# A change to a kernel

A Trainium2 kernel in raw Bass for eight cores. Each change is traced through the code before it is run; then its result is given, and at the end why.

## The inputs

From the reference program:

~~~python
kernel_name = 'mk_macaron_d1_jaxref_r4_b54d39'
_drawn_inputs = setup_inputs
def setup_inputs(seed: int=0):
    np.random.seed(seed)
    _w = jnp.asarray
    def _L0_attn_setup():
        import jax, jax.numpy as jnp
        import numpy as np
        D_MODEL = 256
        NUM_HEADS = 16
        D_K = D_MODEL // NUM_HEADS
        THETA = 10000.0
        NEG_INF = -1000000000.0
        def _rope(x, positions):
            half = D_K // 2
            inv_freq = 1.0 / THETA ** (jnp.arange(0, D_K, 2, dtype=jnp.float32) / D_K)
            angles = positions.astype(jnp.float32)[:, None] * inv_freq
            cos, sin = (jnp.cos(angles), jnp.sin(angles))
            xe = x[..., 0::2]
            xo = x[..., 1::2]
            re = xe * cos - xo * sin
            ro = xe * sin + xo * cos
            return jnp.stack([re, ro], axis=-1).reshape(x.shape).astype(x.dtype)
        key = jax.random.key(seed)
        ks = jax.random.split(key, 5)
        sigma = np.sqrt(2.0 / (D_MODEL + D_MODEL))
        x = jax.random.normal(ks[0], (2, 512, D_MODEL), dtype=jnp.float32)
        mk = lambda k: (sigma * jax.random.normal(k, (D_MODEL, D_MODEL))).astype(jnp.float32)
        return {'x': x, 'Wq': mk(ks[1]), 'bq': jnp.zeros((D_MODEL,), jnp.float32), 'Wk': mk(ks[2]), 'bk': jnp.zeros((D_MODEL,), jnp.float32), 'Wv': mk(ks[3]), 'bv': jnp.zeros((D_MODEL,), jnp.float32), 'Wo': mk(ks[4]), 'bo': jnp.zeros((D_MODEL,), jnp.float32), 'token_positions': jnp.arange(512, dtype=jnp.int64) if jax.config.jax_enable_x64 else jnp.arange(512, dtype=jnp.int32)}
    _L0_attn_in = _L0_attn_setup()
    def _L0_ffn_setup():
        import jax, jax.numpy as jnp
        import numpy as np
        TOP_K = 2
        key = jax.random.key(seed)
        k1, k2, k3 = jax.random.split(key, 3)
        B, S, H, E = (4, 512, 256, 8)
        hidden_states = jax.random.normal(k1, (B, S, H), dtype=jnp.float32)
        Wg = jax.random.normal(k2, (H, E), dtype=jnp.float32) * H ** (-0.5)
        We = jax.random.normal(k3, (E, H, H), dtype=jnp.float32) * H ** (-0.5)
        be = jnp.zeros((E, H), dtype=jnp.float32)
        return {'hidden_states': hidden_states, 'Wg': Wg, 'We': We, 'be': be}
    _L0_ffn_in = _L0_ffn_setup()
    _d = {'L0_attn_x': _L0_attn_in['x'], 'L0_attn_Wq': _L0_attn_in['Wq'], 'L0_attn_bq': _L0_attn_in['bq'], 'L0_attn_Wk': _L0_attn_in['Wk'], 'L0_attn_bk': _L0_attn_in['bk'], 'L0_attn_Wv': _L0_attn_in['Wv'], 'L0_attn_bv': _L0_attn_in['bv'], 'L0_attn_Wo': _L0_attn_in['Wo'], 'L0_attn_bo': _L0_attn_in['bo'], 'L0_attn_token_positions': _L0_attn_in['token_positions'], 'L0_ffn_Wg': _L0_ffn_in['Wg'], 'L0_ffn_We': _L0_ffn_in['We'], 'L0_ffn_be': _L0_ffn_in['be']}
    _x0 = _d['L0_attn_x']
    _d['L0_attn_x'] = jax.random.normal(jax.random.fold_in(jax.random.key(seed), 1), (16, 1024, 256), dtype=_x0.dtype)
    del _x0
    return _d
def setup_inputs(seed=0):
    import zlib
    import numpy as np
    out = dict(_drawn_inputs(seed))
    spreads = {'L0_attn_bq': (0.0, 0.314),
     'L0_attn_bk': (0.0, 0.393),
     'L0_attn_bv': (0.0, 0.1),
     'L0_attn_bo': (0.0, 0.1),
     'L0_ffn_be': (0.0, 0.1)}
    factors = {}
    for name, (base, spread) in spreads.items():
        noise = np.random.default_rng([zlib.crc32(name.encode()), seed]).standard_normal(out[name].shape)
        drawn = base * np.exp(spread * noise) if base else spread * noise
        out[name] = jnp.asarray(drawn.astype(out[name].dtype))
    for name, factor in factors.items():
        out[name] = (out[name] * factor).astype(out[name].dtype)
    return out
~~~

## The kernel

This version passes the check below. Parts that the changes do not touch are left out, as marked.

~~~python
from contextlib import ExitStack
import numpy as np
import concourse.bass as bass
from concourse import mybir
F32 = mybir.dt.float32
FR = mybir.dt.float32r
U32 = mybir.dt.uint32
ALU = mybir.AluOpType
ACT = mybir.ActivationFunctionType
P = 128
CORES = 8
BATCHES = 16
B, S, D = BATCHES // CORES, 1024, 256
H, DK, E = 16, 16, 8
KC = D // P
UNIT = 512
TILES = UNIT // P
UNITS = B * S // UNIT
HG = 4
GROUPS = H // HG
ALL_GROUPS = B * GROUPS
KT = S // P
MT = HG * KT
EPS = 1e-5
THETA = 10000.0
MASKED = -1e30
# ... lines 27 to 33 stand in the diff
    __getattr__ = dict.__getitem__
    __setattr__ = dict.__setitem__
class Chain:
    def __init__(self, eng, sem):
        self.eng, self.sem, self.k = eng, sem, 0
    def done(self, ins):
        ins.then_inc(self.sem, 1)
        self.k += 1
    def wait(self):
        self.eng.wait_ge(self.sem, self.k)
class Arena:
    def __init__(self, nc, start):
        self.nc, self.at = nc, start
    def take(self, name, shape, dt=F32):
        size = int(np.prod(shape[1:])) * 4
        tensor = self.nc.alloc_sbuf_tensor_at(name, shape, dt, offset=self.at)
        self.at += -(-size // 32) * 32
        return tensor
def rows(ap, unit):
    return ap[:, bass.ds(unit * TILES, TILES), :]
def exists(unit):
    return 0 <= unit < UNITS
LAG = 2
SLOTS = 4
BANKS = 4
HALF = MT // 2
QT = KT // 2
def max_items():
    halves = [[(j, qt, head) for qt in range(QT) for head in range(HG)] for j in range(2)]
# ... lines 63 to 68 stand in the diff
    return head, j * QT + qt
def max_column(item):
    j, qt, head = item
    return j * HALF + (head % 2 * PAIRS + head // 2) * QT + qt
def max_count(item):
    return [i for i in ITEMS if turned_half(i) is None].index(item) + 1
def turned_half(item):
    return {"turn0": 0, "turn1": 1}.get(item)
def chunks(item):
    return 1 if turned_half(item) is not None or tile_place(item)[1] < QT else 2
def max_ring():
    ring, pos = {}, 0
    for item in ITEMS:
        size = 1 if turned_half(item) is None and chunks(item) == 1 else 2
        ring[item] = (pos, size)
        pos += size
    assert all(p % size == 0 for p, size in ring.values())
    return ring, pos
def score_plan():
    return [(j, kt, max(0, kt - 4 * j) * P, kt >= 4 * j) for j in range(2) for kt in range(4 * j + 4)]
LAST = ("sswsmswosmmsssmswsssmwwsssssssssw"
        "ossswsswsssssswsswssssssswsssssssw")
def front_order(plan):
    done = len(ITEMS) - CARRY
    work = {"s": [("score", r, (h, h)) for r in range(len(plan)) for h in range(HG)],
            "w": [("weigh", (r - LAG) % len(plan), 0) for r in range(len(plan))],
            "o": [("sums", 1, 1), ("sums", 0, 0)],
# ... lines 96 to 109 stand in the diff
            due = (r * HG + place + 1) * len(pieces) // scores
            member = None
# ... lines 112 to 119 stand in the diff
            if place == 1:
                order.append(("weigh", (r - LAG) % len(plan), 0))
# ... lines 122 to 128 stand in the diff
N_STAGES = {"attend0": 0, "turn0": 0, "turn1": 6, "turn2": 7, "turn3": 9, "attend1": 10, "attend2": 13,
            "attend3": 16, "turn_a": 21, "a_hi": 25, "bias": 28, "proj": 32, "a_lo": 42, "rs": 49, "x2": 52,
            "norm": 66}
V_STAGES = {"turn": 7, "hi": 14, "lo": 15, "router": 16, "logits": 19, "gates": 28, "first0": 30, "top": 34,
            "logits_out": 41, "acc": 46, "gap": 48, "bias": 48, "gates_out": 50, "first1": 50}
N_START, V_START = (23, 75), (83,)
class Kernel:
    def __init__(self, nc, ctx, args):
        self.nc, self.ctx = nc, ctx
        (self.x, self.Wq, self.bq, self.Wk, self.bk, self.Wv, self.bv, self.Wo, self.bo,
         self.Wg, self.We, self.be, self.cos, self.sin, self.out) = args
        tiled = lambda ap: ap.rearrange("(n p) d -> p n d", p=P)
        scratch = lambda name, shape: nc.dram_tensor(name, shape, F32, kind="Internal").ap()
        self.x_v = tiled(self.x.rearrange("b s d -> (b s) d"))
        self.out_v = tiled(self.out.rearrange("b s d -> (b s) d"))
        self.x1_v, self.v_v = tiled(scratch("x1", (B * S, D))), tiled(scratch("v", (B * S, D)))
        self.qs = scratch("q_split", (B, 2, DK, 2, H, S // 2))
        self.ks = scratch("k_split", (B, 2, DK, H, S))
        self.os = scratch("o_sums", (B, GROUPS, HG, DK + 1, S))
        self.place()
        self.w, self.a, self.b, self.c = self.weights(), self.phase_a(), self.phase_b(), self.phase_c()
    def sem(self, name):
        return self.ctx.enter_context(self.nc.semaphore(name))
    def sems(self, tag, names):
        return State(**{n: self.sem(f"{n}_{tag}") for n in names.split()})
    def place(self):
        nc = self.nc
        m = self.mem = State()
        a = m.a = State()
        c = m.c = State()
        token_tiles = lambda arena, name: arena.take(name, [P, TILES, D])
        turned_parts = lambda arena, name: [arena.take(f"{name}{k}", [P, KC, UNIT], FR) for k in range(2)]
        square = lambda arena, name: [arena.take(f"{name}{k}", [P, KC, D], FR) for k in range(2)]
        keep = Arena(nc, -(-nc.sbuf_base // 32) * 32)
        m.ident = keep.take("ident", [P, P])
        m.We = [keep.take(f"We{k}", [P, KC, E * D], FR) for k in range(2)]
        m.Wg = [keep.take(f"Wg{k}", [P, KC, P], FR) for k in range(2)]
        m.be = keep.take("be", [P, TILES, D], FR)
        m.Wo = square(keep, "Wo")
        m.iota, m.nhalf = keep.take("iota", [P, E]), keep.take("nhalf", [P, TILES])
        m.iota_int = keep.take("iota_int", [P, E], mybir.dt.int32)
        m.bo, m.bv, m.bqk = keep.take("bo", [P, D]), keep.take("bv", [P, D]), keep.take("bqk", [P, 2, 2])
        m.lT = keep.take("lT", [P, P])
        m.m8, m.i8 = keep.take("m8", [P, TILES, 8]), keep.take("i8", [P, TILES, 8], U32)
# ... lines 173 to 185 left out
        m.Q, m.K = [], []
        def operands(arena):
            for _ in range(2):
                m.Q.append(arena.take(f"Qop{len(m.Q)}", [P, 2, PAIRS, S // 2], FR))
                m.K.append(arena.take(f"Kop{len(m.K)}", [P, PAIRS, S], FR))
        at, b, c0 = (Arena(nc, keep.at) for _ in range(3))
# ... lines 192 to 197 left out
        at, b = Arena(nc, b.at), Arena(nc, b.at)
# ... lines 199 to 203 left out
        at, b, c0 = Arena(nc, at.at), Arena(nc, at.at), Arena(nc, at.at)
# ... lines 205 to 216 left out
        at, b = Arena(nc, at.at), Arena(nc, at.at)
        a.odd.append(token_tiles(at, "odda1"))
        a.acc.append(token_tiles(at, "acca1"))
        m.V1 = [b.take(f"V1{g}", [P, KT, HG, 2 * DK]) for g in range(2)]
        assert at.at == b.at
        at, b = Arena(nc, at.at), Arena(nc, at.at)
# ... lines 223 to 232 left out
        m.W = [b.take(f"W{n}", [P, HG, 512]) for n in range(SLOTS)]
# ... lines 234 to 260 left out
    def sp_spread_bias(self, sp):
        m, w = self.mem, self.w
        sp.wait_ge(w.small_ready, 1)
        for i in range(TILES):
            for n, part in enumerate((0, 0, 1)):
                row = 32 * i + E * n
                sp.dma_start(m.be[row:row + E, i, :].bitcast(F32),
                             m.be_parts[part][:].bitcast(F32)).then_inc(w.bias_spread, 16)
    def pool_constants(self, pool):
# ... lines 270 to 272 left out
        pool.affine_select(out=m.ident[:], in_=m.ident[:], compare_op=ALU.not_equal, fill=1.0,
# ... lines 274 to 303 left out
    def dve_small(self, dve):
        m, w = self.mem, self.w
        own = Chain(dve, w.own)
        def split(hi, lo, src):
            own.done(dve.tensor_copy(hi, src))
            own.wait()
            own.done(dve.tensor_tensor(lo, src, hi.bitcast(F32), ALU.subtract))
# ... lines 311 to 315 left out
        own.wait()
        dve.drain().then_inc(w.small_ready, 1)
# ... lines 318 to 335 left out
    def dve_moments(self, dve, own, src, ln, i):
        own.done(dve.bn_stats(ln.st[:, i, :], src[:, i, :]))
    def dve_mv(self, dve, own, ln, n):
        own.wait()
        for i in range(TILES):
            own.done(dve.bn_aggr(ln.mv[:, i, :], ln.st[:, i, :]))
        own.wait()
        if n > 0:
            dve.wait_ge(ln.rs_ready, n)
        own.done(dve.tensor_scalar(ln.ve[:], ln.mv[:, :, 1], EPS, None, ALU.add))
        dve.tensor_scalar(ln.nm[:], ln.mv[:, :, 0], -1.0, None, ALU.mult).then_inc(ln.mv_ready, 1)
    def pool_rs(self, pool, ln, own, n):
# ... lines 348 to 350 left out
        own.done(pool.tensor_tensor(ln.rs[:], ln.ve[:], self.mem.nhalf[:], ALU.pow))
        own.wait()
# ... lines 353 to 367 left out
    def turn(self, pe, s, src, bank, pair, signal):
# ... lines 369 to 382 left out
    def pe_experts(self, pe, s, u, i, half):
        m = self.mem
        tile = u * TILES + i
        for c in (2 * half, 2 * half + 1):
            if tile == 0 and s is self.a:
# ... lines 388 to 392 left out
    def pe_turn_unit(self, pe, s, v):
        for pair in range(2):
# ... lines 395 to 397 left out
            self.turn(pe, s, s.ln.xn, pair, pair, s.turned)
# ... lines 399 to 426 left out
    def dve_router(self, dve, s, own, v):
# ... lines 428 to 430 left out
        for i in range(TILES):
            own.done(dve.max(m.m8[:, i, :], L[:, i, 0:E]))
        own.wait()
        for i in range(TILES):
            own.done(dve.max_index(m.i8[:, i, :], m.m8[:, i, :], L[:, i, 0:E]))
        dve.tensor_tensor(m.d[:], m.m8[:, :, 1], m.m8[:, :, 0], ALU.subtract).then_inc(s.gap_ready, 1)
        own.wait()
        own.done(dve.tensor_copy(m.top[:], m.i8[:, :, 0:2]))
        dve.wait_ge(s.e2_ready, v + 1)
        own.done(dve.tensor_scalar(m.den[:], m.e2[:], 2.0, 2.0, ALU.mult, ALU.add))
        own.wait()
        own.done(dve.reciprocal(m.g[:, :, 0], m.den[:]))
        own.wait()
        own.done(dve.tensor_tensor(m.g[:, :, 1], m.e2[:], m.g[:, :, 0], ALU.mult))
        wide = [P, TILES, 2, E]
        own.done(dve.tensor_tensor(m.hot[:], m.iota[:].unsqueeze(1).unsqueeze(1).to_broadcast(wide),
                                   m.top[:].unsqueeze(3).to_broadcast(wide), ALU.is_equal))
        own.wait()
        own.done(dve.tensor_tensor(m.G[:], m.hot[:], m.g[:].unsqueeze(3).to_broadcast(wide), ALU.mult))
        own.wait()
        gates = m.gates[v % 2]
        own.done(dve.tensor_tensor(gates[:], m.G[:, :, 0, :], m.G[:, :, 1, :], ALU.add))
        own.wait()
        own.done(dve.tensor_copy(m.Gh[:], gates[:]))
        own.wait()
        own.done(dve.tensor_copy(m.Gw[:, :, 0:E], m.Gh[:].bitcast(F32)))
        own.done(dve.tensor_copy(m.Gw[:, :, 2 * E:3 * E], m.Gh[:].bitcast(F32)))
# ... lines 458 to 484 left out
    def dve_combine(self, dve, s, own, u, i, half):
# ... lines 486 to 490 left out
        for c in (2 * half, 2 * half + 1):
            if c:
                own.wait()
            dve.wait_ge(s.experts, tile * 4 + c + 1)
            own.done(dve.scalar_tensor_tensor(out=acc, in0=s.psE[:, c, 0:D], scalar=gates[:, i, 2 * c:2 * c + 1],
# ... lines 496 to 499 left out
            else:
                dve.wait_ge(s.combined, tile * 4 + c)
                ins = dve.scalar_tensor_tensor(out=odd, in0=s.psE[:, c, D:2 * D], scalar=gate, in1=odd,
# ... lines 503 to 531 left out
        at = bass.ds(p % 2 * UNIT, UNIT)
# ... lines 533 to 561 left out
    def pe_tail(self, pe):
        m, s, w = self.mem, self.a, self.w
        def turn(p):
            for pair in range(2):
# ... lines 566 to 568 left out
                self.turn(pe, s, s.ln2.xn, 2 + pair, pair, s.turned2)
# ... lines 570 to 590 left out
        return {"turn": turn, "project_q": lambda p: project(p, 0), "project_k": lambda p: project(p, 1),
                "project_v": project_v}
    def pe_step_a(self, pe, u):
# ... lines 594 to 618 left out
        if exists(p):
            tail["turn"](p)
# ... lines 621 to 711 left out
    def rotate(self, eng, own, t, p, signal):
        m, s = self.mem, self.a
        at = slice(p % 2 * UNIT, (p % 2 + 1) * UNIT)
# ... lines 715 to 717 left out
        for e in range(2):
            own.done(eng.tensor_tensor(m.prod[t][0][:], m.raw[t][0][:], (m.cos, m.sin)[e][:, at], ALU.mult))
            own.done(eng.tensor_tensor(m.prod[t][1][:], m.raw[t][1][:], (m.sin, m.cos)[e][:, at], ALU.mult))
            own.wait()
# ... lines 722 to 757 left out
    def dve_tail(self, dve, own):
        m, s = self.mem, self.a
        def stats(p):
            for i in range(TILES):
                dve.wait_ge(s.summed, TILES * p + i + 1)
                self.dve_moments(dve, own, s.acc[p % 2], s.ln2, i)
            self.dve_mv(dve, own, s.ln2, p)
        def lo(p):
            for pair in range(2):
                dve.wait_ge(s.hi2, 2 * p + pair + 1)
                a = slice(pair * 2 * P, (pair + 1) * 2 * P)
                dve.tensor_tensor(m.x2T[1][:, :, a], self.turned_view(s, 2 + pair),
                                  m.x2T[0][:, :, a].bitcast(F32), ALU.subtract).then_inc(s.lo2, 1)
        return {"stats": stats, "lo": lo, "rotate_q": lambda p: self.rotate(dve, own, 0, p, s.rot_q),
                "lo_q": lambda p: self.split_lo(dve, 0, p)}
    def dve_step_a(self, dve, own, u):
        m, s, tail = self.mem, self.a, self.dve_tail(dve, own)
# ... lines 775 to 809 left out
        if exists(v):
            if v >= 2:
                dve.wait_ge(s.x1_stored[v % 2], 16 * (v // 2))
                dve.wait_ge(s.ln2.xn_ready, 2 * v - 2)
            self.dve_acc_set(dve, s, v)
        if exists(p):
            tail["lo_q"](p)
        if u == 0:
            for square in range(2, 4):
                self.dve_square(dve, square)
        if exists(u):
            self.dve_combine(dve, s, own, u, 3, 0)
            self.dve_combine(dve, s, own, u, 3, 1)
    def fill(self, tail, step):
        for place, item in enumerate(ITEMS[:FILL]):
            for stage, at in TAIL_AT.items():
                if at == place and stage in tail:
                    tail[stage](UNITS - 1)
            step(0, item)
    def phase_b(self):
        m = self.mem
        s = self.sems("b", "v_loaded v_spread setup own_p scores_m maxed nb_ready m_turned m_out scores exps kept "
                      "rows_used sums_out own_d")
        s.qk_loaded, s.rows_set = ([self.sem(f"{n}{g}") for g in range(BUFFERS)] for n in ("qk_loaded", "rows_set"))
        s.o_stored, s.m_loaded = ([self.sem(f"{name}{n}") for n in range(2)] for name in ("o_stored", "m_loaded"))
        s.plan = score_plan()
        s.R, s.diag = len(s.plan), sum(r[3] for r in s.plan)
        s.orders = [step_order(s.plan, g) for g in range(ALL_GROUPS)]
        s.ring, s.ring_length = max_ring()
        assert GROUPS * s.ring_length % BANKS == 0
        s.psM = m.ps[0][:].rearrange("p b n -> p (b n)")
        s.psS, s.psO = [m.ps[1][:, n, :] for n in range(3)], m.ps[1][:, 3, :]
        return s
    def columns(self, g, item, width):
        c = (self.b.ring_length * g + self.b.ring[item][0]) % BANKS * 512
        return slice(c, c + width)
    def last_user(self, item):
        s = self.b
        p = s.ring[item][0] + s.ring[item][1] - 1 - BANKS
        for back in range(2):
            for other, (q, size) in s.ring.items():
                if q <= p + back * s.ring_length < q + size:
                    return other, back
    def sp_load_qk(self, sp, g):
# ... lines 854 to 862 stand in the diff
            both_q, both_k = q.rearrange("t d j h n -> (t d) j h n"), k.rearrange("t d h n -> (t d) h n")
            for dst, src in ((m.Q[n][at:at + 2 * DK], both_q), (m.Q[n][at + 2 * DK:at + 3 * DK], q[0]),
                             (m.K[n][at:at + DK], k[0]), (m.K[n][at + DK:at + 3 * DK], both_k)):
                sp.dma_start(dst.bitcast(F32), src).then_inc(s.qk_loaded[n], 16)
    QK_LOADS = 16 * 8
    def sp_load_v(self, sp, b):
        sp.dma_start(self.mem.Vraw[:], self.v_v[:, bass.ds(b * KT, KT), :]).then_inc(self.b.v_loaded, 16)
    def sp_load_maxima(self, sp, g, j):
        m, s = self.mem, self.b
        sp.wait_ge(s.m_out, 2 * g + j + 1)
        for member in range(2):
            for part in range(2):
                at, of = member * PAIR + QK_ROWS + part, part * HALF + member * HALF // 2
                row = m.Q[g % BUFFERS][at:at + 1, j].bitcast(F32)
                sp.dma_start(row.rearrange("p h (t n) -> p (h t) n", n=P),
                             m.mT[j][of:of + HALF // 2, :].bitcast(F32)).then_inc(s.m_loaded[j], 16)
    M_LOADS = 16 * 4
    def sp_store_sums(self, sp, g):
        m, s = self.mem, self.b
        sp.wait_ge(s.sums_out, 2 * g + 2)
        for h in range(HG):
            sp.dma_start(self.os[g // GROUPS, g % GROUPS, h],
                         m.O[g % 2][32 * h:32 * h + DK + 1, :]).then_inc(s.o_stored[g % 2], 16)
    def sp_step_b(self, sp, g):
        s = self.b
        b, hg = divmod(g, GROUPS)
        self.sp_load_maxima(sp, g, 1)
        if g + 3 < ALL_GROUPS:
            self.sp_load_qk(sp, g + 3)
        if g > 0:
            self.sp_store_sums(sp, g - 1)
        if hg == 2 and b + 1 < B:
            sp.wait_ge(s.v_spread, g + 2)
            self.sp_load_v(sp, b + 1)
        if g + 1 < ALL_GROUPS:
            self.sp_load_maxima(sp, g + 1, 0)
    def pool_rows(self, pool, own, n):
        for at in (PAIR // 2, PAIR + PAIR // 2):
            own.done(pool.memset(self.mem.Q[n][at:at + PAIR // 2].bitcast(F32), 0.0))
# ... lines 902 to 907 stand in the diff
        own.wait()
        pool.affine_select(out=m.mask[:, S - P:S], in_=m.mask[:, S - P:S], compare_op=ALU.is_ge, fill=MASKED,
                           base=0, pattern=[[-1, P]], channel_multiplier=1).then_inc(s.setup, 1)
    def pool_spread_v(self, pool, g):
        m, s = self.mem, self.b
        b, hg = divmod(g, GROUPS)
        pool.wait_ge(s.v_loaded, 16 * b + 16)
        if g == 0:
            pool.wait_ge(self.a.consts, self.CONSTS)
        if g >= 2:
            pool.wait_ge(s.rows_used, s.R * (g - 1))
        for h in range(HG):
            c = (hg * HG + h) * DK
            ins = pool.tensor_tensor(m.V1[hg % 2][:, :, h, 0:DK], m.Vraw[:, :, c:c + DK],
                                     m.bv[:, c:c + DK].unsqueeze(1).to_broadcast([P, KT, DK]), ALU.add)
        ins.then_inc(s.v_spread, 1)
    def pool_group_1(self, pool, own):
        m, a = self.mem, self.a
        pool.wait_ge(a.summed, TILES * UNITS)
        pool.wait_ge(a.ln2.rs_ready, UNITS)
        pool.wait_ge(a.ln2.xn_ready, 2 * UNITS - 2)
        pool.wait_ge(a.x1_stored[0], 16 * UNITS // 2)
        self.pool_rows(pool, own, 2)
        self.pool_rows(pool, own, 3)
        pool.wait_ge(a.ln2.xn_ready, 2 * UNITS)
        pool.wait_ge(a.x1_stored[1], 16 * UNITS // 2)
        for g in range(2):
            own.done(pool.memset(m.V1[g][:], 1.0))
        own.wait()
    def pool_group_2(self, pool, own):
        a, s = self.a, self.b
        pool.wait_ge(a.v_ready, 2 * UNITS)
        pool.wait_ge(a.rot_q, 2 * UNITS)
        pool.wait_ge(a.rot_k, 2 * UNITS)
        pool.wait_ge(s.kept, s.diag // 2)
        self.pool_rows(pool, own, 4)
        self.pool_rows(pool, own, 5)
    def pool_step_b(self, pool, own, g, front):
        s = self.b
        for place, (kind, r, h) in enumerate(s.orders[g]):
            front(place)
            if kind == "score" and h[1] == HG - 1 and s.plan[r][3]:
                j, kt, c0, diag = s.plan[r]
                pool.wait_ge(s.exps, HG * (g * s.R + r + 1))
                W = self.mem.W[r % SLOTS][:, :, c0:c0 + P]
                pool.affine_select(out=W, in_=W, compare_op=ALU.is_ge, fill=0.0, base=0,
                                   pattern=[[0, HG], [1, P]], channel_multiplier=-1).then_inc(s.kept, 1)
                if r == 3 and g == 0:
# ... lines 956 to 967 stand in the diff
        dve.wait_ge(s.scores_m, g * MT + max_count(item))
        tile = s.psM[:, self.columns(g, item, w)]
        dve.tensor_tensor_reduce(tile, tile, m.mask[:, S - w:S], 1.0, LOWEST, ALU.add, ALU.max,
                                 m.mx[:, column:column + 1]).then_inc(s.maxed, 1)
    def dve_negate(self, dve, own, g, j):
        m, s = self.mem, self.b
        a = slice(j * HALF, (j + 1) * HALF)
        dve.wait_ge(s.maxed, g * MT + (j + 1) * HALF)
        if g > 0:
            dve.wait_ge(s.m_turned, 2 * g - 1 + j)
        own.done(dve.tensor_scalar(m.NB[:, j, 0], m.mx[:, a], -1.0, None, ALU.mult))
# ... lines 979 to 989 stand in the diff
        j = turned_half(item)
        if j is not None:
            act.wait_ge(s.m_turned, 2 * g + j + 1)
            if g > 0:
                act.wait_ge(s.m_loaded[j], self.M_LOADS * g)
            act.activation(m.mT[j][:], s.psM[0:2 * HALF, self.columns(g, item, P)], ACT.Copy).then_inc(s.m_out, 1)
    def act_take_sums(self, act, g, j):
        m, s = self.mem, self.b
        if g == 0 and j == 0:
            act.wait_ge(self.a.qk_stored, 128 * UNITS)
        act.wait_ge(s.rows_used, g * s.R + (4, s.R)[j])
        if j == 0 and g >= 2:
            act.wait_ge(s.o_stored[g % 2], 16 * HG * (g // 2))
        act.activation(m.O[g % 2][:, j * 512:(j + 1) * 512], s.psO, ACT.Copy).then_inc(s.sums_out, 1)
    def act_wait_slot(self, act, n):
        a = self.a
        for t in range(2):
            if n == 0:
                act.wait_ge((a.rot_q, a.rot_k)[t], 2 * UNITS)
            if n == 2:
                act.wait_ge(a.qk_hi[t], 2 * UNITS)
                act.wait_ge(a.qk_lo[t], 2 * UNITS)
        if n == 3:
            act.wait_ge(a.qk_stored, 128 * UNITS)
    def act_step_b(self, act, g, front):
        m, s = self.mem, self.b
        for place, (kind, r, h) in enumerate(s.orders[g]):
            front(place)
            if kind == "score":
                row = g * s.R + r
                head, nth = h
                if row < SLOTS and nth == 0:
                    self.act_wait_slot(act, row)
                act.wait_ge(s.scores, row * HG + nth + 1)
                if nth == 0 and row >= SLOTS:
                    act.wait_ge(s.rows_used, row - SLOTS + 1)
                c0 = s.plan[r][2]
                act.activation(m.W[r % SLOTS][:, head, c0:512], s.psS[(r * HG + nth) % 3][:, c0:512], ACT.Exp,
                               scale=float(DK) ** -0.5).then_inc(s.exps, 1)
            if kind == "max":
                self.act_max(act, g + r, h[0])
            if kind == "sums" and g >= r:
                self.act_take_sums(act, g - r, h)
    def pe_wait_banks(self, pe, g, item):
        s = self.b
        user, back = self.last_user(item)
        if back and g == 0:
            return
        if turned_half(user) is not None:
            pe.wait_ge(s.m_out, 2 * (g - back) + turned_half(user) + 1)
        else:
            pe.wait_ge(s.maxed, (g - back) * MT + max_count(user))
    def pe_max(self, pe, g, item, chunk=None):
        m, s = self.mem, self.b
        if not chunk:
            self.pe_wait_banks(pe, g, item)
        j = turned_half(item)
        if j is not None:
            pe.wait_ge(s.nb_ready, 2 * g + j + 1)
            pe.transpose(s.psM[0:2 * HALF, self.columns(g, item, P)],
                         m.NB[:, j].bitcast(F32).rearrange("p k t -> p (k t)"), m.ident[:]).then_inc(s.m_turned, 1)
            return
        h, qt = tile_place(item)
        n = g % BUFFERS
        if g == 0 and item == ITEMS[0]:
            pe.wait_ge(self.a.combined, 4 * TILES * UNITS)
        if item == ITEMS[0]:
            pe.wait_ge(s.qk_loaded[n], self.QK_LOADS * (g // BUFFERS + 1))
        w, at = (qt + 1) * P, h % 2 * PAIR
        for piece in range(chunks(item)):
            if chunk in (None, piece):
                c = piece * 512
# ... lines 1062 to 1069 stand in the diff
        m, s = self.mem, self.b
        j, kt, c0, diag = s.plan[r]
        head, nth = h
        row, at = (g * s.R + r) * HG + nth, head % 2 * PAIR
        if row == 0:
            pe.wait_ge(self.a.v_out, 2 * UNITS)
            pe.wait_ge(self.a.acc_set, 2 * UNITS)
        if kt == 0 and nth == 0:
            pe.wait_ge(s.m_loaded[j], self.M_LOADS * (g + 1))
# ... lines 1079 to 1086 stand in the diff
        if diag:
            pe.wait_ge(s.kept, g * s.diag + sum(q[3] for q in s.plan[:r + 1]))
        else:
            pe.wait_ge(s.exps, (g * s.R + r + 1) * HG)
        if r == 0:
            pe.wait_ge(s.v_spread, g + 1)
        if kt == 0 and (g > 0 or j > 0):
            pe.wait_ge(s.sums_out, 2 * g + j)
        for h in range(HG):
            ins = pe.matmul(s.psO[32 * h:32 * h + 32, c0:512], m.V1[g % 2][:, kt, h, :],
                            m.W[r % SLOTS][:, h, c0:512], start=(kt == 0), stop=(kt == 4 * j + 3))
        ins.then_inc(s.rows_used, 1)
    def pe_step_b(self, pe, g, front):
        s = self.b
        for place, (kind, r, k) in enumerate(s.orders[g]):
            front(place)
            if kind == "score":
                self.pe_score(pe, g, r, k)
            elif kind == "max":
                self.pe_max(pe, g + r, *k)
            elif kind == "weigh":
                if r < s.R - LAG:
                    self.pe_weigh(pe, g, r)
                elif g > 0:
                    self.pe_weigh(pe, g - 1, r)
    def phase_c(self):
        s = self.ffn_state("c", self.mem.c, self.mem.ps[1], self.mem.ps[0],
                           "o_turned attn_ready a_turned a_hi a_lo proj x2_ready x1_biased")
        s.x1_loaded, s.o_loaded, s.out_stored = ([self.sem(f"{n}{h}") for h in range(2)]
                                                 for n in ("x1_loaded", "o_loaded", "out_stored"))
        return s
    def sp_load_unit(self, sp, v):
        m, s, b = self.mem, self.c, self.b
        if v % 2 == 0:
            for n in range(2):
                sp.wait_ge(b.o_stored[n], 16 * HG * GROUPS // 2 * (v // 2 + 1))
        if v == 0:
            sp.wait_ge(b.exps, (ALL_GROUPS - 2) * b.R * HG)
            for n in range(2):
                sp.wait_ge(self.a.x1_stored[n], 16 * UNITS // 2)
        if v >= 2:
            sp.wait_ge(s.o_turned, TILES * (v - 1))
        src = self.os[v // 2, :, :, :, v % 2 * UNIT:(v % 2 + 1) * UNIT].rearrange("g h r n -> (g h r) n")
        sp.dma_start(m.OT[v % 2][:, 0:self.whole, :], src[0:self.whole * P].rearrange(
# ... lines 1131 to 1148 left out
    def pe_front(self, pe):
        m, s, w = self.mem, self.c, self.w
        def turn_sums(n, i):
            if n == 0 and i == 0:
                pe.wait_ge(self.b.maxed, ALL_GROUPS * MT)
                pe.wait_ge(self.b.m_out, 2 * ALL_GROUPS)
# ... lines 1155 to 1164 left out
        def turn_attn(n):
            pe.wait_ge(s.attn_ready, TILES * n + TILES)
            for pair in range(2):
                self.turn(pe, s, m.attn, 2 + pair, pair, s.a_turned)
# ... lines 1169 to 1178 left out
        def first(half):
            pe.wait_ge(self.b.exps, ALL_GROUPS * self.b.R * HG)
            pe.wait_ge(self.b.sums_out, 2 * ALL_GROUPS)
            self.pe_experts(pe, s, 0, 0, half)
        n_stages = {f"turn{i}": lambda n, i=i: turn_sums(n, i) for i in range(TILES)}
        return ({**n_stages, "turn_a": turn_attn, "proj": proj},
                {"turn": lambda v: self.pe_turn_unit(pe, s, v), "router": lambda v: self.pe_router(pe, s, v),
# ... lines 1186 to 1202 left out
    def pool_front(self, pool, own):
        m, s = self.mem, self.c
        def bias(n):
            pool.wait_ge(s.x1_loaded[n % 2], 16 * (n // 2) + 16)
            for i in range(TILES):
                ins = pool.tensor_tensor(s.X[n % 2][:, i, :], s.X[n % 2][:, i, :], m.bo[:], ALU.add)
            ins.then_inc(s.x1_biased, 1)
        return {"bias": bias, "rs": lambda n: self.pool_rs(pool, s.ln, own, n)}, {}
    def dve_front(self, dve, own):
        m, s = self.mem, self.c
        def attend(n, i):
# ... lines 1214 to 1217 left out
            own.done(dve.reciprocal(m.rc[:, i, :], ps[:, :, DK]))
            own.wait()
# ... lines 1220 to 1246 left out
    def front(self, stages, g):
        todo = {}
        for kind, places, starts in ((0, N_STAGES, N_START), (1, V_STAGES, V_START)):
            for unit, start in enumerate(starts):
                for stage, at in places.items():
                    if stage in stages[kind] and g == ALL_GROUPS - 1:
                        todo.setdefault(start + at, []).append((stages[kind][stage], unit))
# ... lines 1254 to 1263 left out
    def program(self):
# ... lines 1265 to 1267 left out
        def _(sp):
# ... lines 1269 to 1281 left out
            for g in range(ALL_GROUPS):
                self.sp_step_b(sp, g)
                if g == ALL_GROUPS - 2:
                    self.sp_load_unit(sp, 0)
                    self.sp_load_unit(sp, 1)
            self.sp_store_sums(sp, ALL_GROUPS - 1)
# ... lines 1288 to 1292 left out
        def _(pe):
# ... lines 1294 to 1296 left out
            self.fill(self.pe_tail(pe), lambda g, item: self.pe_max(pe, g, item))
            n_stages, v_stages = self.pe_front(pe)
            for g in range(ALL_GROUPS):
                front = self.front((n_stages, v_stages), g)
                self.pe_step_b(pe, g, front)
            for r in range(b.R - LAG, b.R):
                self.pe_weigh(pe, ALL_GROUPS - 1, r)
            self.front_rest(front)
            for u in range(UNITS):
# ... lines 1306 to 1308 left out
                if v:
                    v_stages["turn"](u + 1)
                if u > 0:
                    self.pe_experts(pe, c, u, 0, 1)
                if n:
                    n_stages["turn0"](u + 2)
                    n_stages["turn1"](u + 2)
# ... lines 1316 to 1337 left out
        def _(act):
# ... lines 1339 to 1341 left out
            self.fill(self.act_tail(act), lambda g, item: self.act_max(act, g, item))
            n_stages, v_stages = self.act_front(act)
            for g in range(ALL_GROUPS):
                front = self.front((n_stages, v_stages), g)
                self.act_step_b(act, g, front)
            self.act_take_sums(act, ALL_GROUPS - 1, 1)
# ... lines 1348 to 1353 left out
                if n:
                    n_stages["a_hi"](u + 2)
                if v:
                    v_stages["gates_out"](u + 1)
                if n:
                    n_stages["norm"](u + 2)
        @block.gpsimd
        def _(pool):
            own_a, own_b, own_c = (Chain(pool, x) for x in (a.pool_own, b.own_p, c.pool_own))
            self.pool_constants(pool)
            self.pool_early_b(pool, own_b)
            for u in range(-2, UNITS):
                if u == 1:
                    pool.wait_ge(w.experts_lo, E // 2)
                    pool.wait_ge(w.small_ready, 1)
                    pool.wait_ge(a.summed, TILES)
                    self.pool_rows(pool, own_b, 0)
                    self.pool_rows(pool, own_b, 1)
                self.pool_step_a(pool, own_a, u)
            tail = self.pool_tail(pool, own_a)
            tail["group_1"] = lambda p: self.pool_group_1(pool, own_b)
            self.fill(tail, lambda g, item: None)
            self.pool_spread_v(pool, 0)
            n_stages, v_stages = self.pool_front(pool, own_c)
            for g in range(ALL_GROUPS):
                front = self.front((n_stages, v_stages), g)
                self.pool_step_b(pool, own_b, g, front)
            self.front_rest(front)
            for u in range(UNITS):
                n = exists(u + 2)
                if n:
                    n_stages["bias"](u + 2)
                self.pool_sum(pool, c, u, 0)
                self.pool_sum(pool, c, u, 1)
                if n:
                    n_stages["rs"](u + 2)
                self.pool_sum(pool, c, u, 2)
                self.pool_sum(pool, c, u, 3)
        @block.vector
        def _(dve):
            own_a, own_b, own_c = (Chain(dve, x) for x in (a.own, b.own_d, c.own))
            dve.memset(m.Gw[:], 0.0).then_inc(a.gw_zero, 1)
            dve.wait_ge(a.gw_zero, 1)
            for u in range(-2, UNITS):
# ... lines 1398 to 1404 stand in the diff
                self.dve_step_b(dve, own_b, g, front)
            self.front_rest(front)
            for u in range(UNITS):
                v, n = exists(u + 1), exists(u + 2)
                self.dve_combine(dve, c, own_c, u, 0, 0)
                if v:
                    v_stages["lo"](u + 1)
                self.dve_combine(dve, c, own_c, u, 0, 1)
                if n:
                    n_stages["attend0"](u + 2)
                    n_stages["attend1"](u + 2)
                self.dve_combine(dve, c, own_c, u, 1, 0)
                if n:
                    n_stages["attend2"](u + 2)
                    n_stages["attend3"](u + 2)
                if v:
                    v_stages["top"](u + 1)
                self.dve_combine(dve, c, own_c, u, 1, 1)
                if n:
                    n_stages["a_lo"](u + 2)
                self.dve_combine(dve, c, own_c, u, 2, 0)
                self.dve_combine(dve, c, own_c, u, 2, 1)
                if n:
                    n_stages["x2"](u + 2)
                if v:
                    v_stages["acc"](u + 1)
                self.dve_combine(dve, c, own_c, u, 3, 0)
                self.dve_combine(dve, c, own_c, u, 3, 1)
def macaron_kernel(nc, *args):
    with ExitStack() as ctx:
        Kernel(nc, ctx, args).program()
_INS = ["L0_attn_x", "L0_attn_Wq", "L0_attn_bq", "L0_attn_Wk", "L0_attn_bk", "L0_attn_Wv", "L0_attn_bv",
        "L0_attn_Wo", "L0_attn_bo", "L0_ffn_Wg", "L0_ffn_We", "L0_ffn_be"]
def rope_tables():
    freq = (np.float32(1.0) / np.float32(THETA) ** (np.arange(0, DK, 2, dtype=np.float32) / np.float32(DK)))
    angle = freq.astype(np.float32)[:, None] * np.arange(S, dtype=np.float32)[None, :]
    return [np.ascontiguousarray(np.tile(f(angle).astype(np.float32), (H, 1))) for f in (np.cos, np.sin)]
def kernel(**inputs):
    import concourse.bacc as _bacc
    from concourse.bass_utils import run_bass_kernel_spmd as _run
    nc = _bacc.Bacc("TRN2", target_bir_lowering=False, num_devices=1)
    shared, args = {}, []
    given = [(n, np.ascontiguousarray(inputs[n])) for n in _INS]
    given += list(zip(("rope_cos", "rope_sin"), rope_tables()))
    for name, array in given:
        shape = (B, S, D) if name == "L0_attn_x" else array.shape
        shared[f"in_{name}_dram"] = array
        args.append(nc.dram_tensor(f"in_{name}_dram", shape, mybir.dt.from_np(array.dtype), kind="ExternalInput").ap())
    args.append(nc.dram_tensor("out_0_dram", (B, S, D), F32, kind="ExternalOutput").ap())
# ... lines 1454 to 1458 left out
~~~

## The check

Each version is built for the chip and then run in the instruction-level simulator with its race detector on. The run must end, and the outputs must be finite and agree with the reference within bounds. A version can fail by a data race, a semaphore race, a deadlock, NaN or inf, wrong values, a read of memory that it has not written, or a refusal by the build. The simulator fills memory that was never written with NaN and refuses most reads of bytes that still belong to an earlier tile.

## Change 1, to the kernel above

~~~diff
--- before.py
+++ after.py
@@ -27,7 +27,6 @@
 LOWEST = -3e38
 PAIR = P // 2
 QK_ROWS = 3 * DK
-SCORE_ROWS = QK_ROWS + 2
 PAIRS = HG // 2
 BUFFERS = 6
 class State(dict):
@@ -63,6 +62,7 @@
     return [*halves[0], "turn0", *halves[1], "turn1"]
 ITEMS = max_items()
 CARRY = 5
+TURN_AFTER = 2
 FILL = 25
 def tile_place(item):
     j, qt, head = item
@@ -96,14 +96,20 @@
             "m": [("max", 0, (item, None)) for item in ITEMS[done:]]}
     order = [work[kind].pop(0) for kind in LAST]
     assert not any(work.values())
-    return order
+    return [x for step in order for x in ((("negate", 0, 1), step) if step[2] == ("turn1", None) else (step,))]
 def step_order(plan, g):
     if g + 1 == ALL_GROUPS:
         return front_order(plan)
     done = FILL if g == 0 else len(ITEMS) - CARRY
     items = [(0, i) for i in ITEMS[done:]] + [(1, i) for i in ITEMS[:len(ITEMS) - CARRY]]
-    pieces = [(back, item, c) for back, item in items for c in range(chunks(item))]
-    scores, order, sent = len(plan) * HG, [], 0
+    pieces = [(back, item, c) for back, item in items for c in range(chunks(item)) if turned_half(item) is None]
+    negated = {}
+    for back, item in items:
+        if turned_half(item) is None:
+            last = back, item, chunks(item) - 1
+        else:
+            negated[last] = back, item
+    scores, order, sent, turns = len(plan) * HG, [], 0, []
     for r in range(len(plan)):
         heads = list(range(HG))
         for place in range(HG):
@@ -112,8 +118,14 @@
             while sent < due:
                 back, item, c = pieces[sent]
                 order.append(("max", back, (item, c)))
-                member = None if turned_half(item) is not None else tile_place(item)[0] % 2
+                member = tile_place(item)[0] % 2
                 sent += 1
+                if turns and sent >= turns[0][0]:
+                    order.append(turns.pop(0)[1])
+                if (back, item, c) in negated:
+                    after, turn = negated[back, item, c]
+                    order.append(("negate", after, turned_half(turn)))
+                    turns.append((sent + TURN_AFTER, ("max", after, (turn, None))))
             head = next((h for h in heads if h % 2 != member), heads[0])
             heads.remove(head)
             order.append(("score", r, (head, place)))
@@ -122,7 +134,7 @@
                 if r in (LAG - 1, LAG + 3):
                     order.append(("sums", 1, 1) if r == LAG - 1 else ("sums", 0, 0))
     assert sent == len(pieces)
-    return order
+    return order + [turn for at, turn in turns]
 TAIL_AT = {"stats": 0, "norm": 3, "hi": 7, "out_q": 8, "out_k": 8, "lo": 8, "out_v": 9, "turn": 10, "rs": 10,
            "project_q": 12, "group_1": 13, "rotate_q": 13, "project_k": 14, "rotate_k": 14, "hi_q": 15,
            "project_v": 15, "lo_q": 17, "lo_k": 18, "hi_k": 21}
@@ -854,9 +866,7 @@
         m, s = self.mem, self.b
         b, hg = divmod(g, GROUPS)
         n = g % BUFFERS
-        sp.wait_ge(s.rows_set[n], 1)
-        if g >= BUFFERS:
-            sp.wait_ge(s.exps, (g - BUFFERS + 1) * s.R * HG)
+        sp.wait_ge(s.rows_set[n], g // BUFFERS + 1)
         for member in range(2):
             heads, at = slice(hg * HG + member, (hg + 1) * HG, 2), member * PAIR
             q, k = self.qs[b, :, :, :, heads, :], self.ks[b, :, :, heads, :]
@@ -902,6 +912,15 @@
             own.done(pool.memset(self.mem.K[n][at:at + PAIR // 2].bitcast(F32), 1.0))
         own.wait()
         pool.drain().then_inc(self.b.rows_set[n], 1)
+    def pool_rows_again(self, pool, own, n):
+        s = self.b
+        pool.wait_ge(s.exps, (n + 1) * s.R * HG)
+        pool.wait_ge(s.v_spread, n + 3)
+        for at in (PAIR // 2, PAIR + PAIR // 2):
+            own.done(pool.memset(self.mem.Q[n][at:at + PAIR // 2].bitcast(F32), 0.0))
+            own.done(pool.memset(self.mem.K[n][at:at + PAIR // 2].bitcast(F32), 1.0))
+        own.wait()
+        pool.drain().then_inc(s.rows_set[n], 1)
     def pool_early_b(self, pool, own):
         m, s = self.mem, self.b
         own.done(pool.memset(m.mask[:], 0.0))
@@ -956,12 +975,10 @@
                     self.pool_group_2(pool, own)
                 if r == 3 and g + 1 < ALL_GROUPS:
                     self.pool_spread_v(pool, g + 1)
+                if r == 3 and 1 <= g <= ALL_GROUPS - BUFFERS:
+                    self.pool_rows_again(pool, own, g - 1)
     def dve_max(self, dve, own, g, item):
         m, s = self.mem, self.b
-        j = turned_half(item)
-        if j is not None:
-            self.dve_negate(dve, own, g, j)
-            return
         w, column = (tile_place(item)[1] + 1) * P, max_column(item)
         if g == 0 and item == ITEMS[0]:
             dve.wait_ge(s.setup, 1)
@@ -979,11 +996,18 @@
         own.wait()
         dve.scalar_tensor_tensor(out=m.NB[:, j, 1], in0=m.mx[:, a], scalar=-1.0, in1=m.NB[:, j, 0].bitcast(F32),
                                  op0=ALU.mult, op1=ALU.subtract).then_inc(s.nb_ready, 1)
+    def dve_fill(self, dve, own, g, item):
+        if turned_half(item) is None:
+            self.dve_max(dve, own, g, item)
+        else:
+            self.dve_negate(dve, own, g, turned_half(item))
     def dve_step_b(self, dve, own, g, front):
         s = self.b
         for place, (kind, r, k) in enumerate(s.orders[g]):
             front(place)
-            if kind == "max" and k[1] in (None, 0):
+            if kind == "negate":
+                self.dve_negate(dve, own, g + r, k)
+            if kind == "max" and k[1] in (None, 0) and turned_half(k[0]) is None:
                 self.dve_max(dve, own, g + r, k[0])
     def act_max(self, act, g, item):
         m, s = self.mem, self.b
@@ -1062,8 +1086,8 @@
                 cols = min(512, max(w - c, 256))
                 to = self.columns(g, item, c).stop
                 ins = pe.matmul(s.psM[:, to:to + cols],
-                                m.Q[n][at:at + QK_ROWS, item[0], h // 2, qt % QT * P:(qt % QT + 1) * P],
-                                m.K[n][at:at + QK_ROWS, h // 2, c:c + cols], start=True, stop=True)
+                                m.Q[n][at:at + PAIR, item[0], h // 2, qt % QT * P:(qt % QT + 1) * P],
+                                m.K[n][at:at + PAIR, h // 2, c:c + cols], start=True, stop=True)
                 if piece == chunks(item) - 1:
                     ins.then_inc(s.scores_m, 1)
     def pe_score(self, pe, g, r, h):
@@ -1079,8 +1103,8 @@
         if row >= 3:
             pe.wait_ge(s.exps, row - 2)
         c, Q, K = min(c0, 256), m.Q[g % BUFFERS], m.K[g % BUFFERS]
-        pe.matmul(s.psS[row % 3][:, c:512], K[at:at + SCORE_ROWS, head // 2, kt * P:(kt + 1) * P],
-                  Q[at:at + SCORE_ROWS, j, head // 2, c:512], start=True, stop=True).then_inc(s.scores, 1)
+        pe.matmul(s.psS[row % 3][:, c:512], K[at:at + PAIR, head // 2, kt * P:(kt + 1) * P],
+                  Q[at:at + PAIR, j, head // 2, c:512], start=True, stop=True).then_inc(s.scores, 1)
     def pe_weigh(self, pe, g, r):
         m, s = self.mem, self.b
         j, kt, c0, diag = s.plan[r]
@@ -1398,7 +1422,7 @@
                 if u == -1:
                     self.dve_small(dve)
                 self.dve_step_a(dve, own_a, u)
-            self.fill(self.dve_tail(dve, own_a), lambda g, item: self.dve_max(dve, own_b, g, item))
+            self.fill(self.dve_tail(dve, own_a), lambda g, item: self.dve_fill(dve, own_b, g, item))
             n_stages, v_stages = self.dve_front(dve, own_c)
             for g in range(ALL_GROUPS):
                 front = self.front((n_stages, v_stages), g)
~~~

### Trace

1. Hunks in order.
- `SCORE_ROWS` is removed.
- `TURN_AFTER = 2` is added.
- `front_order` inserts `("negate", 0, 1)` before turn1.
- `step_order` takes turns out of `pieces`, emits `negate` at once and the turn two pieces later.
- `sp_load_qk` waits on `rows_set[n]` at `g // BUFFERS + 1` and loses its `exps` wait.
- `pool_rows_again` is new, called at r == 3 for 1 <= g <= 2.
- DVE: `dve_max` loses the turn branch; `dve_fill` and the `negate` kind take it.
- PE: max matmuls contract 64 rows instead of 48, and scores 64 instead of 50.

2. Sizes. `ITEMS` has 16 half-0 items (indices 0-15), turn0 at 16, 16 half-1 items (17-32) and turn1 at 33. In the ring, half 0 takes positions 0-15, turn0 16-17, half 1 18-49 and turn1 50-51. The length is 52, a multiple of 4, so every group starts at bank 0.

3. Does the late turn0 collide with items that pass it? The last half-0 piece records `sent + 2`. The next item (position 18, banks 2-3) has two chunks, so turn0 is emitted right after it, before position 20. Position 20 has p = 17, so `last_user` is turn0 and PE waits `m_out` 2g+1; turn0 precedes it. Turn0 itself has p = 13 and waits the `maxed` of item 13, the last user of banks 0-1. Position 18 has p = 15, item 15. The bank order holds.

4. Turn1 of group g. The last half-1 item is at 48-49, banks 0-1. The next pieces are items 0 and 1 of g+1, one chunk each, in banks 0 and 1; their p is -4 and -3, wrapping to 48 and 49, so they wait that item's `maxed`. Then turn1 goes out in bank 2, having waited position 47's item. Item 2 has p = -2, wrapping to 50: turn1, already emitted. Two pieces is exactly the room in both cases, so `pe_wait_banks` never waits on something later in the PE queue.

5. Are turns lost or late? For g >= 1 the pieces are 4*2 + 16 + 12*2 = 48 against 48 scores, one per score. Turn1 comes at the tenth piece, before score index 9. PE first needs `m_loaded[1]` at r = 4, score index 16. For g = 0 there are 8*2 + 40 = 56 pieces; turn1 needs 18 sent, and (i+1)*56//48 >= 18 first at i = 15. It is emitted before score 15, one score ahead of the wait at 16. Turn0 of g+1 follows piece 26, or 34 for g = 0, well before the next step. Leftover `turns` are empty at the end.

6. The DVE side. `dve_negate(g + r, k)` gets back and the half. It waits `maxed` at g*32 + (j+1)*16, raised by this same queue's earlier maxima: the last item's chunk-0 entry precedes its `negate`. Its `m_turned` wait 2g-1+j names the previous group's turn of the same half, earlier in the order. Until that turn finishes `NB[:, j]` is untouched, and `NB[:, 1-j]` is a separate slice. Negate of (g+1, 0) comes after turn1(g) in the order too. `mx` columns of half j are rewritten only a group later, behind a `scores_m` wait for a max matmul that PE issues after the turn, which itself waited for the negate's `nb_ready`.

7. Other consumers of the new kind. Pool tests `kind == "score"` before indexing `h[1]`; ACT and PE branch by kind, so the integer in `negate` is never indexed. DVE excludes turn items from `dve_max`. In the fill, `dve_fill` sends turn0 to `dve_negate`, and PE still turns it immediately in `ITEMS` order.

8. Last group. Turn1 was `LAST` index 20; negate is now at 20 and turn1 at 21. The order grows from 67 to 68. `turn_sums` at place 23 waits `m_out` 2*ALL_GROUPS, which turn1 at 21 supplies. Only 12 scores precede it, fewer than the 16 before r = 4. Front stages from 23 on now come one work item earlier on all engines alike; the bodies of several stages and of `front` are left out, so their own waits are not judged. No printed one becomes unsatisfied: `first` waits all `exps` at places past the loop (83 + 30).

9. What is in the extra max rows? The max matmul now reads Q rows 48-63 and K rows 48-63 of each member. `pool_rows` sets partitions 32-63 and 96-127 of Q to 0.0 and of K to 1.0; the loads then cover rows up to 48. Rows 48 and 49 of Q receive the maxima by DMA. Could a max matmul see its own group's maxima? `sp_load_maxima(g, j)` waits `m_out` 2g+j+1, behind turn, negate and every max of half j. It writes `Q[..., j]` only, while half-1 matmuls read `Q[..., 1]`. So each max reads zeros there and adds 0*1.

10. Could group 6 or 7 see maxima left by group 0 or 1? This is what `pool_rows_again` handles: g = 1 and 2 give n = 0 and 1. It waits `exps` >= (n+1)*48. Those exps follow group n's scores, which follow `m_loaded[0]` and `m_loaded[1]` and `qk_loaded`, so earlier DMA writes and PE reads of buffer n are all behind the memsets. Group n's max matmuls are behind the maxima loads too.

11. The removed SP `exps` wait. For g = 6, SP waits `rows_set[0]` >= 2; for g = 7, `rows_set[1]` >= 2. The second increment sits on a drain after `own.wait()`, itself after the Pool's `exps` wait, so both the WAR on the load and the memset-before-load order are carried. Groups 0-5 wait for 1. SP needs value 2 at steps 3 and 4, while Pool gives it in steps 1 and 2: no cycle. The second increment comes causally after SP's first wait through load, score and exps, so no wait is ambiguous.

12. The `v_spread` wait n+3 at g = n+1: `pool_spread_v(g + 1)` has just run, making n+3 increments. It is met by the instruction ahead, on the same engine.

13. Score rows. Rows 50-63 add 0*1, finite and written. Buffers 2-5 get the same from `pool_group_1` and `pool_group_2`, before their `rows_set`. PE reads the memset bytes after `qk_loaded`, whose loads waited `rows_set`.

14. Legality. Operands start at partition 0 or 64 with 64 rows, both operands alike, so the row tile is the 64-row one. The Trainium skill's PSUM page makes writes from different row tiles into one bank a collision. Score banks wait `exps` row-2, and max banks wait their last user, so two members never share a live bank. `member` still steers the head. The outputs are the same columns.

15. Weighing. The riskiest new access is the max matmul's read of Q rows 48-49 in reused buffers 0 and 1. It is closed by `sp.wait_ge(s.rows_set[n], g // BUFFERS + 1)` behind the second memset. The second risk is the turn delay, which fits the ring exactly. What remains is the unseen front stages moved by one place. The forecast is that the version will pass.

Verdict before the run: it passes the check (chance of passing: 88 in 100).

### Result

The version passed the check.

## Why change 1 passed

A near version failed with a data race:

~~~text
RaceCondition: Serialization hazard (Pool instruction with Q7 core 2 writing SBUF partitions 32-47 then Pool instruction with Q7 core 0 writing SBUF partitions 32-47): the earlier instruction is Pool instruction #129 and engine Pool is only synchronized with Pool instructions through #123 when the current instruction issues; two Q7 cores both reading, or both writing, the same 16 SBUF partitions at the same time can corrupt data and hang the Pool engine (seen on trn2 hardware). Make the Pool engine wait for the earlier instruction's completion before it issues the current one.
Earlier instruction:
[cut]
~~~

From that version to this one:

~~~diff
--- before.py
+++ after.py
@@ -916,4 +916,5 @@
         s = self.b
         pool.wait_ge(s.exps, (n + 1) * s.R * HG)
+        pool.wait_ge(s.v_spread, n + 3)
         for at in (PAIR // 2, PAIR + PAIR // 2):
             own.done(pool.memset(self.mem.Q[n][at:at + PAIR // 2].bitcast(F32), 0.0))
~~~

The most fragile place is the Pool queue at `r == 3`. There `pool_spread_v(pool, g + 1)` is directly followed by `pool_rows_again`.

The spread's `tensor_tensor` writes `V1` from partition 0, so Q7 core 2 serves partitions 32-47. The memsets of `Q[n]` and `K[n]` start at `PAIR // 2` = 32, so core 0 serves those same partitions. The buffers differ, but the message forbids two cores both writing the same 16 partitions unless Pool has waited for the earlier instruction.

`pool.wait_ge(s.exps, (n + 1) * s.R * HG)` concerns ScalarE's exponentials of group n and says nothing about the spread just issued. `pool.wait_ge(s.v_spread, n + 3)` does. There is one spread before the loop and one per step through g = n + 1, which makes n + 3 increments. Each increment sits on the last of four `tensor_tensor` instructions. Every core takes its shares in order, so that completion covers the earlier ones as well.

The near version lacks only this line and stops on core 2 against core 0, both writing 32-47. The pair is likely a spread `tensor_tensor` and the first memset, since the operands are cut.

Inside the helper, starts 32 and 96 give the cores disjoint partitions. `own.wait()` and the drain protect what follows.

The trace in hindsight. The forecast was right. Steps 9 to 11 soundly close the data side: zeros in rows 48-49 of reused buffers, and the reload behind the second `rows_set`. Steps 2 to 5 close the turn order, and their counts recount correctly (52 ring positions, 48 and 56 pieces).

Step 12, however, counts n + 3 correctly and then only says the wait is "met by the instruction ahead, on the same engine". It checks that the wait can be met and leaves out why it is needed, so the Q7 core overlap was never examined. Step 15 names another access as riskiest.

Step 8 left the hidden front stages unjudged. The pass settles the moved places for the check, though not for the chip.

To carry over. When a Pool instruction starting at partition 32 or 96 is added behind one starting at 0, work out which Q7 core serves each 16 partitions and require a wait on the earlier instruction's completion, even if the buffers differ.
